# A change to a kernel

A Trainium2 kernel in raw Bass. Each change is traced through the code before it is run; then its result is given, and at the end why.

## The inputs

From the reference program:

~~~python
kernel_name = 'mk_flamingo_gated_d2_seqx_r8_927d6c'
~~~

The reference program's inputs, by name, type and shape:

~~~text
x: float32 [2, 512, 128]
ctx_1024: float32 [2, 154, 128]
g_xattn: float32 [2]
g_ffn: float32 [2]
L0_xattn_Wq: float32 [128, 1024]
L0_xattn_Wk: float32 [128, 1024]
L0_xattn_Wv: float32 [128, 1024]
L0_xattn_Wo: float32 [1024, 128]
L0_xattn_bo: float32 [128]
L0_xattn_q_gamma: float32 [64]
L0_xattn_q_beta: float32 [64]
L0_xattn_k_gamma: float32 [64]
L0_xattn_k_beta: float32 [64]
L0_ffn_w_router: float32 [8, 128]
L0_ffn_w_gate: float32 [256, 128]
L0_ffn_w_down: float32 [8, 128, 256]
L1_xattn_fm_w: float32 [8, 8]
L1_xattn_fm_b: float32 [8]
L1_xattn_fc_w: float32 [128, 256]
L1_xattn_fc_b: float32 [128]
L1_ffn_Wr: float32 [128, 8]
L1_ffn_br: float32 [8]
L1_ffn_W1: float32 [8, 128, 512]
L1_ffn_b1: float32 [8, 512]
L1_ffn_W2: float32 [8, 512, 128]
L1_ffn_b2: float32 [8, 128]
~~~

## The kernel

This version passes the check below. Parts that the changes do not touch are left out, as marked.

~~~python
from contextlib import ExitStack
import numpy as np
import concourse.bass as bass
from concourse import mybir
ALU = mybir.AluOpType
ACT = mybir.ActivationFunctionType
AX = mybir.AxisListType
F32 = mybir.dt.float32
F16 = mybir.dt.float16
BF16 = mybir.dt.bfloat16
U32 = mybir.dt.uint32
P = 128
B, N, D = 2, 512, 128
M = 154
KA, KC, KCP = 128, 26, 32
KW = KA + KCP
TB = N // P
T = B * TB
NH, HD = 16, 64
G = 4
NG = NH // G
GT = B * NG
EPS = 1e-5
# ... lines 24 to 26 left out
FD = 16
NB = (N * B + E1 * (P - 1)) // P
WS = 64.0
ROW = {}
# ... lines 31 to 35 left out
ROWS = _at
def build(nc, x_d, out_d, rows_d, ident_d, tri_d, ctx_d, wq_d, wk_d, wv_d, wo_d, fm_d,
          wgate_d, wdown_d, wrouter_d, fcw_d, wr_d, w1_d, b1_d, w2_d, b2_d):
    with ExitStack() as ctx:
        def sb(name, shape, dt=F32):
            return ctx.enter_context(nc.sbuf_tensor(name, shape, dt))
        def sem(name):
            return ctx.enter_context(nc.semaphore(name))
# ... lines 44 to 46 left out
        e32 = sb("e32", [P, G + 1, N])
        eh = sb("eh", [P, 2, G + 1, N], F16)
        el = sb("el", [P, 2, G + 1, N], F16)
        e_flat = e32[:].rearrange("p a b -> p (a b)")
        eh_flat = eh[:].rearrange("p z a b -> p (z a b)").bitcast(F32)
# ... lines 52 to 60 left out
        def row(name):
            a, b = ROW[name]
            return rows[:, a:b]
        ident16 = sb("ident16", [P, P], F16)
        identb = sb("identb", [P, P], BF16)
        big = sb("big", [P, 5 * 2048 + T * NH * P], F16)
        wsp = big[:, 0:5 * 2048].rearrange("p (i v n) -> p i v n", i=5, v=2)
        c16 = sb("c16", [P, 2, 2 * B * P], F16)
        th = sb("th", [P, 4])
        hmean = sb("hmean", [P, 2, NH])
# ... lines 71 to 79 left out
        km = work[:, 0:4096].rearrange("p (c h a d) -> p c h a d", c=2, h=NH, a=2)
        kT = sb("kT", [P, 2, B, NH, KW], F16)
        qn = work[:, 6144:8192].rearrange("p (z h d) -> p z h d", z=2, h=NH)
        qs = big[:, 5 * 2048:].rearrange("p (t h a d) -> p t h a d", t=T, h=NH, a=2)
        qT = sb("qT", [P, 3, G, N], F16)
        va = sb("va", [P, 2, B, NH, HD + 1], F16)
        vc = sb("vc", [P, 2, B, NH, HD + 1], F16)
        mx = sb("mx", [P, 2, TB, G])
        m12 = sb("m12", [P, 2, TB, 2, G], BF16)
        mT = sb("mT", [2 * G, 2, N], BF16)
        kf = e_flat[:, 0:2 * G * KW].rearrange("p (z h k) -> p z h k", z=2, h=G)
# ... lines 91 to 97 left out
        onesb = sb("onesb", [P, P], BF16)
        wgs = sb("wgs", [P, 2, F0], F16)
        fcs = sb("fcs", [P, 2, 2 * D], F16)
        gt = sb("gt", [P, 8, T, 8])
        g1 = sb("g1", [P, 4, T])
# ... lines 103 to 109 left out
        hs = work[:, 0:2048].rearrange("p (c n) -> p c n", c=2)
        hh0 = work[:, 2048:4096].bitcast(F16).rearrange("p (c v n) -> p c v n", c=2, v=2)
        yw = work[:, 4096:6144].rearrange("p (z e d) -> p z e d", z=2, e=E0)
        fk = stage[:, 4096:5120].rearrange("p (c h d) -> p c h d", c=2 * B, h=NH)
# ... lines 114 to 122 left out
        va1, vc1 = (v[:].rearrange("p v b h d -> p (v b h d)")[:, 0:B * NH * 3 * V1].bitcast(BF16)
                    .rearrange("p (b h a d) -> p b h a d", b=B, h=NH, a=3) for v in (va, vc))
        fms = sb("fms", [P, 2, D], F16)
        osum1 = work[:, 0:T * NH * 3 * V1].rearrange("p (t h d) -> p t h d", t=T, h=NH)
        os1 = stage[:, 0:T * NH * V1].rearrange("p (t h d) -> p t h d", t=T, h=NH)
# ... lines 128 to 146 left out
        xs_d = nc.dram_tensor("sorted_tokens", (NB * P, D), F32, kind="Internal").ap()
        ys_d = nc.dram_tensor("sorted_outputs", (NB * P, D), F32, kind="Internal").ap()
        ps = ctx.enter_context(nc.psum_tensor("ps", [P, 8, 512], F32))
# ... lines 150 to 245 left out
        def per_layer(name):
            return [sem(f"{name}{k}") for k in range(2)]
        s_qt = per_layer("queries_transposed")
        s_qea = per_layer("queries_out_act")
        s_qed = per_layer("queries_out_dve")
        s_s1 = per_layer("scores_for_max")
        s_mx = per_layer("maxima")
        s_ms = per_layer("maxima_split")
        s_mt = per_layer("maxima_transposed")
        s_md = per_layer("maxima_in_stacks")
        s_me = per_layer("maxima_out")
        s_s2 = per_layer("scores_a")
        s_s2c = per_layer("scores_c")
        s_e = per_layer("exps_a")
        s_ec = per_layer("exps_c")
        s_eha = per_layer("exps_hi_act")
        s_ehp = per_layer("exps_hi_pool")
        s_el = per_layer("exps_lo")
        s_pv = per_layer("weighted_values")
        s_pve = per_layer("weighted_values_out")
        s_on = sem("heads_normalised")
        s_ot = sem("heads_transposed")
# ... lines 268 to 273 left out
        s_bo = sem("bias_added")
        s_x = sem("residual_updated")
        JOBS = (("kv", 0), ("kv", 1), ("q", 0), ("q", 1), ("q", 2), ("q", 3), ("kv", 2), ("kv", 3),
                ("q", 4), ("q", 5), ("q", 6), ("q", 7))
        NJ = len(JOBS)
        KTJOB = (3, 4, 5, 6, 9, 10, 11, 12)
        PROJ = []
        for _n in range(NJ):
            kind, i = JOBS[_n]
            PROJ.append(("k" if kind == "kv" else "q", i))
            if _n and JOBS[_n - 1][0] == "kv":
                PROJ.append(("km", JOBS[_n - 1][1]))
            if kind == "kv":
                PROJ.append(("v", i))
        def job_of(what, i):
            return JOBS.index(("q" if what == "q" else "kv", i))
        def pair(n):
            b = 2 * (n % 3)
            return ps[:, b:b + 2, :]
        def pair_of(what, i):
            return pair(PROJ.index((what, i)))
        kT1 = kT[:].bitcast(BF16)
        q_stack = (qs.rearrange("p t h a d -> p t h (a d)"), qs1.rearrange("p t h a d -> p t h (a d)"))
        q_T = (qT[:], qT[:].bitcast(BF16))
        ident_q = (ident16, identb)
        QK = (P, 6 * FD)
        SCALE = (1.0, D ** -0.5)
        KPARTS = ((kT[:, 0], kT[:, 1]), (kT1[:, 0],))
        QM = (P - 1, 6 * FD)
        SK = (P, P)
        VW = (HD + 1, 3 * (FD + 1))
        osums = (osum, osum1)
        def pv_parts(k, b, h, c):
            if k == 0:
                v = vc if c else va
                return ((0, v[:, 0, b, h, :]), (0, v[:, 1, b, h, :]), (1, v[:, 0, b, h, :]))
            v = (vc1 if c else va1)[:, b, h].rearrange("p a d -> p (a d)")
            return ((0, v), (1, v[:, 0:2 * V1]))
        def groups():
            return range(-2, GT + 1)
        def where(g, j):
            return G * g + j, g // NG, G * (g % NG) + j
        MROWS = (1, 2)
        m_T = (mT[:].bitcast(F16), mT[:])
        m_1 = (m12[:].bitcast(F16), m12[:])
        def attention_pe(pe, k):
            qTk = q_T[k]
            def scores_for_max(g, j):
                i, b, h = where(g, j)
                if j == 0:
                    pe.wait_ge(s_qea[k], g + 1)
                if j == 2:
                    pe.wait_ge(s_qed[k], g + 1)
                for half in range(2):
                    if i:
                        pe.wait_ge(s_mx[k], 2 * (i - 1) + half + 1)
                    for u in range(2):
                        t = 2 * half + u
                        last = pe.matmul(ps[:, half, u * M:u * M + M], qTk[0:QK[k], g % 3, j, t * P:t * P + P],
                                         KPARTS[k][0][0:QK[k], b, h, 0:M], start=True, stop=True)
                    last.then_inc(s_s1[k], 1)
            def scores(g, j):
                i, b, h = where(g, j)
                if j == 0:
                    pe.wait_ge(s_md[k], 16 * MROWS[k] * (g + 1))
                if i >= 2:
                    pe.wait_ge(s_e[k], i - 1)
                n = len(KPARTS[k])
                for q, kk in enumerate(KPARTS[k]):
                    last = pe.matmul(ps[:, 2 + i % 2, :], kk[0:SK[k], b, h, 0:KA], qTk[0:SK[k], g % 3, j, :],
                                     start=(q == 0), stop=(q == n - 1))
                last.then_inc(s_s2[k], 1)
            def scores_c(g):
                if g:
                    pe.wait_ge(s_ec[k], g)
                n = len(KPARTS[k])
                for q, kk in enumerate(KPARTS[k]):
                    for j in range(G):
                        i, b, h = where(g, j)
                        last = pe.matmul(ps[KCP * j:KCP * j + KCP, 4, :], kk[0:SK[k], b, h, KA:KW],
                                         qTk[0:SK[k], g % 3, j, :], start=(q == 0), stop=(q == n - 1),
                                         tile_position=(0, KCP * j))
                last.then_inc(s_s2c[k], 1)
            def stacks_ready(b):
                if k == 0:
                    pe.wait_ge(s_ql, TB * (b + 1))
                    pe.wait_ge(s_kl, NG * (b + 1))
                else:
                    pe.wait_ge(s_qd, 3 * (b + 1))
                    pe.wait_ge(s_qa, 2 * (b + 1))
                    pe.wait_ge(s_qp, b + 1)
            def queries_in(g, half):
                if g % NG == 0 and half == 0:
                    stacks_ready(g // NG)
                if half:
                    pe.wait_ge(s_qea[k], g + 1)
                elif g:
                    pe.wait_ge(s_me[k], g)
                o = ps[:, 5, :].bitcast(BF16 if k else F16)
                for u in range(2):
                    h = G * (g % NG) + 2 * half + u
                    for t in range(TB):
                        last = pe.transpose(o[0:QK[k], u * N + t * P:u * N + t * P + P],
                                            q_stack[k][:, TB * (g // NG) + t, h, :], ident_q[k][:])
                last.then_inc(s_qt[k], 1)
            def times_values(g, j):
                i, b, h = where(g, j)
                if j == 0:
                    pe.wait_ge(s_el[k], (G + 1) * (g + 1))
                if i >= 2:
                    pe.wait_ge(s_pve[k], i - 1)
                for t in range(TB):
                    out = ps[:, 6 + i % 2, t * VW[k]:(t + 1) * VW[k]]
                    prods = []
                    for c, (slot, lo, hi) in enumerate(((j, 0, KA), (G, KCP * j, KCP * j + KC))):
                        for part, v in pv_parts(k, b, h, c):
                            prods.append(((eh, el)[part][lo:hi, g % 2, slot, t * P:t * P + P], v[lo:hi]))
                    for n, (w, v) in enumerate(prods):
                        last = pe.matmul(out[:, 0:v.shape[1]], w, v, start=(n == 0), stop=(n == len(prods) - 1))
                last.then_inc(s_pv[k], 1)
            def maxima_in(g):
                pe.wait_ge(s_ms[k], g + 1)
                pe.wait_ge(s_qed[k], g + 1)
                o = ps[:, 5, :].bitcast(BF16 if k else F16)
                for t in range(TB):
                    last = pe.transpose(o[0:MROWS[k] * G, t * P:t * P + P],
                                        m_1[k][:, g % 2, t, 0:MROWS[k]].rearrange("p a j -> p (a j)"), ident_q[k][:])
                last.then_inc(s_mt[k], 1)
            for it in groups():
                ahead, now, behind = 0 <= it + 1 < GT, 0 <= it < GT, 0 <= it - 1 < GT
                if ahead:
                    scores_for_max(it + 1, 1)
                if now:
                    scores(it, 0)
                if ahead:
                    scores_for_max(it + 1, 2)
                if now:
                    scores(it, 1)
                if ahead:
                    scores_for_max(it + 1, 3)
                if behind:
                    times_values(it - 1, 0)
                if now:
                    scores(it, 2)
                if ahead:
                    maxima_in(it + 1)
                if now:
                    scores_c(it)
                    scores(it, 3)
                if behind:
                    times_values(it - 1, 1)
                if it + 2 < GT:
                    queries_in(it + 2, 0)
                if behind:
                    times_values(it - 1, 2)
                if it + 2 < GT:
                    queries_in(it + 2, 1)
                    scores_for_max(it + 2, 0)
                if behind:
                    times_values(it - 1, 3)
        def queries_out(eng, k, g, half):
            o = ps[:, 5, :].bitcast(BF16 if k else F16)[0:QK[k], :].rearrange("p (u n) -> p u n", u=2)
            dst = q_T[k][0:QK[k], g % 3, 2 * half:2 * half + 2, :]
            eng.wait_ge(s_qt[k], 2 * g + half + 1)
            if half == 0:
                eng.activation(dst, o, ACT.Copy).then_inc(s_qea[k], 1)
            else:
                eng.tensor_copy(dst, o).then_inc(s_qed[k], 1)
        def maxima_to_stacks(sp, k, g):
            sp.wait_ge(s_me[k], g + 1)
            for a in range(MROWS[k]):
                sp.dma_start(q_T[k][QM[k] + a:QM[k] + a + 1, g % 3, :, :],
                             m_T[k][G * a:G * a + G, g % 2, :]).then_inc(s_md[k], 16)
        ORDER = (0, 1, 2, G, 3)
        def e32_free(eng, k, g, j):
            if g:
                eng.wait_ge(s_el[k], (G + 1) * (g - 1) + ORDER.index(j) + 1)
        def attention_act(act, k, beside=None):
            def exps(g, j):
                if k == 0 and g == 0 and j == 0:
                    act.wait_ge(s_kl, GT)
                i = G * g + j
                act.wait_ge(s_s2[k], i + 1)
                e32_free(act, k, g, j)
                act.activation(e32[:, j, :], ps[:, 2 + i % 2, :], ACT.Exp, scale=SCALE[k]).then_inc(s_e[k], 1)
            def exps_c(g):
                act.wait_ge(s_s2c[k], g + 1)
                e32_free(act, k, g, G)
                act.activation(e32[:, G, :], ps[:, 4, :], ACT.Exp, scale=SCALE[k]).then_inc(s_ec[k], 1)
            def values_out(g, j):
                i, b, h = where(g, j)
                act.wait_ge(s_pv[k], i + 1)
                act.activation(osums[k][:, TB * b:TB * b + TB, h, :],
                               ps[:, 6 + i % 2, 0:TB * VW[k]].rearrange("p (t d) -> p t d", t=TB),
                               ACT.Copy).then_inc(s_pve[k], 1)
            for it in groups():
                ahead, now, behind = 0 <= it + 1 < GT, 0 <= it < GT, 0 <= it - 1 < GT
                if now:
                    exps(it, 0)
                    exps(it, 1)
                    act.wait_ge(s_e[k], G * it + 1)
                    if it >= 2:
                        act.wait_ge(s_pv[k], G * (it - 1))
                    act.activation(eh[:, it % 2, 0, :], e32[:, 0, :], ACT.Copy).then_inc(s_eha[k], 1)
                if behind:
                    values_out(it - 1, 0)
                if now:
                    exps(it, 2)
                if ahead:
                    act.wait_ge(s_mt[k], it + 2)
                    if it >= 1:
                        act.wait_ge(s_md[k], 16 * MROWS[k] * it)
                    act.activation(m_T[k][0:MROWS[k] * G, (it + 1) % 2, :],
                                   ps[0:MROWS[k] * G, 5, :].bitcast(BF16 if k else F16)[:, 0:N],
                                   ACT.Copy).then_inc(s_me[k], 1)
                if now:
                    exps_c(it)
                    exps(it, 3)
                if it + 2 < GT:
                    queries_out(act, k, it + 2, 0)
                if behind:
                    values_out(it - 1, 1)
                if behind:
                    values_out(it - 1, 2)
                    values_out(it - 1, 3)
                if now and beside:
                    beside(it)
        def attention_pool(pool, k, beside=None):
            for g in range(GT):
                for j in ORDER[1:]:
                    if j == G:
                        pool.wait_ge(s_ec[k], g + 1)
                    else:
                        pool.wait_ge(s_e[k], G * g + j + 1)
                    if g >= 2:
                        pool.wait_ge(s_pv[k], G * (g - 1))
                    pool.tensor_scalar(eh[:, g % 2, j, :], e32[:, j, :], 1.0, 0.0, ALU.mult, ALU.add)\
                        .then_inc(s_ehp[k], 1)
                if beside:
                    beside(g)
        def attention_dve(dve, k, link):
            def lo(g):
                for n, j in enumerate(ORDER):
                    if n == 0:
                        dve.wait_ge(s_eha[k], g + 1)
                        if g >= 2:
                            dve.wait_ge(s_pv[k], G * (g - 1))
                    else:
                        dve.wait_ge(s_ehp[k], G * g + n)
                    dve.tensor_tensor(el[:, g % 2, j, :], e32[:, j, :], eh[:, g % 2, j, :], ALU.subtract)\
                       .then_inc(s_el[k], 1)
            def maxima(g, heads):
                for j in heads:
                    i = G * g + j
                    for half in range(2):
                        dve.wait_ge(s_s1[k], 2 * i + half + 1)
                        dve.tensor_reduce(mx[:, g % 2, 2 * half:2 * half + 2, j],
                                          ps[:, half, 0:2 * M].rearrange("p (u m) -> p u m", u=2),
                                          AX.X, ALU.max).then_inc(s_mx[k], 1)
            def maxima_split(g):
                dve.wait_ge(s_mx[k], 2 * G * (g + 1))
                if g >= 2:
                    dve.wait_ge(s_mt[k], g - 1)
                hi = m_1[k][:, g % 2, :, 0, :]
                if k == 0:
                    dve.tensor_copy(hi, mx[:, g % 2]).then_inc(s_ms[k], 1)
                else:
                    link(dve.tensor_copy(hi, mx[:, g % 2]))
                    dve.tensor_tensor(m_1[k][:, g % 2, :, 1, :], mx[:, g % 2], hi, ALU.subtract).then_inc(s_ms[k], 1)
            for it in groups():
                if 0 <= it + 1 < GT:
                    maxima(it + 1, range(1, G))
                    maxima_split(it + 1)
                if 0 <= it < GT:
                    lo(it)
                if it + 2 < GT:
                    maxima(it + 2, (0,))
                    queries_out(dve, k, it + 2, 1)
        on = qs_flat[:, 8192:12288].bitcast(F32)\
            .rearrange("p (z n) -> p z n", z=2)
        HCH = (NH * HD // P, NH * FD // P)
        oT = qs_flat[:, 12288:16384].rearrange("p (z l n) -> p z l n", z=2, l=2)
        def project_out_pe(pe, k, weights):
            C = HCH[k]
            for t in range(T + 1):
                if t < T:
                    if t % 2:
                        pe.wait_ge(s_onp, 4 * k + t // 2 + 1)
                    else:
                        pe.wait_ge(s_on, 4 * k + t // 2 + 1)
                    if t >= 2:
# ... lines 565 to 580 left out
        def project_out_act(act, k):
            C = HCH[k]
            for t in range(T):
                act.wait_ge(s_ot, T * k + t + 1)
                if t >= 2:
                    act.wait_ge(s_wo, T * k + t - 1)
                act.activation(oT[:, t % 2, 0, 0:C * P], ps[:, 2 * (t % 2):2 * (t % 2) + 2, :]
                               .rearrange("p a b -> p (a b)")[:, 0:C * P], ACT.Copy).then_inc(s_oh, 1)
        def normalised(eng, k, o, r, t):
            C, W = HCH[k], o.shape[3]
            if t >= 2:
                eng.wait_ge(s_ot, T * k + t - 1)
            return eng.tensor_tensor(on[:, t % 2, 0:C * P].rearrange("p (h d) -> p h d", d=W), o[:, t],
                                     r[:, t, :].unsqueeze(2).to_broadcast([P, NH, W]), ALU.mult)
        def project_out_pool(pool, k, o, r):
            pool.wait_ge(s_rs, k + 1)
            for t in range(1, T, 2):
                normalised(pool, k, o, r, t).then_inc(s_onp, 1)
        def project_out_dve(dve, k, o, r, midway):
            C = HCH[k]
# ... lines 601 to 613 left out
        def ln_pe(pe, k):
            for t in range(T):
                pe.wait_ge(s_xn, T * k + t + 1)
                pe.transpose(ps[:, 6 + t // 4, (t % 4) * P:(t % 4 + 1) * P], xn[:, t, :], ident[:]).then_inc(s_xt, 1)
        def halves(ap):
            return (ap[:, 0:N], ap[:, N:2 * N])
        def ln_act(act, k):
            for u in range(2):
                act.wait_ge(s_xt, T * k + TB * (u + 1))
                if k in (1, 3):
                    act.activation(halves(xnT)[u], ps[:, 6 + u, :], ACT.Copy).then_inc(s_xf, 1)
                if k < 3:
                    act.activation(halves(xh[:, 0, :])[u], ps[:, 6 + u, :], ACT.Copy).then_inc(s_xhi, 1)
        def ln_dve(dve, k):
            for u in range(2):
                dve.wait_ge(s_xhi, 2 * k + u + 1)
                dve.tensor_tensor(halves(xh[:, 1, :])[u], ps[:, 6 + u, :], halves(xh[:, 0, :])[u],
                                  ALU.subtract).then_inc(s_xlo, 1)
        def router_pe(pe, k):
            pe.wait_ge(s_xf, 2 * k + 2)
            pe.wait_ge(dma["small"], 5 * 16)
            for t in range(T):
                last = pe.matmul(ps[:, 5, t * 8:t * 8 + 8], xnT[:, t * P:t * P + P], wrt[:, k, :], start=True, stop=True)
            last.then_inc(s_rt, 1)
        DVE_TILES = (3, 5, 7)
        def x0_count(t):
            return sum(u not in DVE_TILES for u in range(t + 1))
        LG, EX, GA, MA, MB, KM, CO, TM = range(8)
        def wide(ap):
            return ap.unsqueeze(2).to_broadcast([P, T, 8])
        def iota():
            return rows[:, ROW["iota"][0]:ROW["iota"][1]].unsqueeze(1).to_broadcast([P, T, 8])
# ... lines 646 to 672 left out
        def gates_act(act, k):
            act.wait_ge(s_gm, k + 1)
            act.activation(gt[:, EX], gt[:, LG], ACT.Exp).then_inc(s_ge, 1)
        block = ctx.enter_context(nc.Block())
        @block.sync
        def _(sp):
# ... lines 679 to 693 left out
            sp.dma_start(fcf.rearrange("p (c d) -> p c d", d=D), fcw_d).then_inc(dma["fcw"], 16)
            for g in range(GT):
                maxima_to_stacks(sp, 0, g)
            sp.wait_ge(s_zqb, 1)
# ... lines 698 to 700 left out
            for e in range(E1):
                if e >= 2:
                    for g in range(3) if e == 2 else (e,):
                        maxima_to_stacks(sp, 1, g)
                    sp.wait_ge(s_wl, 2 * (e - 1))
# ... lines 706 to 708 left out
            for q in range(2):
                b0, b1 = 8 * q, min(8 * q + 8, NB)
                sp.dma_start(xs_rows[:, b0:b1, :], xs_d[b0 * P:b1 * P].rearrange("(b p) d -> p b d", p=P))\
                  .then_inc(s_xl[q], 16)
            for q in range(4):
                b0, b1 = 4 * q, min(4 * q + 4, NB)
                sp.wait_ge(s_ye, b1)
                sp.dma_start(ys_d[b0 * P:b1 * P].rearrange("(b p) d -> p b d", p=P), ys_rows[:, b0:b1, :])\
                  .then_inc(s_ys, 16)
            for u in range(2):
                sp.wait_ge(s_x, 6 + u)
                sp.dma_start(out_d.rearrange("(t p) d -> p t d", p=P)[:, TB * u:TB * u + TB],
                             x[:, TB * u:TB * u + TB]).then_inc(s_fin, 16)
            sp.wait_ge(s_fin, 32)
        def heads(ap):
            return ap.rearrange("p (h d) -> p h d", d=HD)
        def bc(ap, shape, axis):
            return ap.unsqueeze(axis).to_broadcast(shape)
        @block.vector
        def _(dve):
            links = [0]
            reciprocals = [0]
            def link(ins, to=None):
                if to is not None:
                    reciprocals[0] += 1
                    ins.then_inc(to, 1)
                    dve.wait_ge(to, reciprocals[0])
                    return
                links[0] += 1
                ins.then_inc(s_dve, 1)
                dve.wait_ge(s_dve, links[0])
            def rsqrt_newton(y, v, t):
                link(dve.tensor_tensor(t, y, y, ALU.mult))
                link(dve.scalar_tensor_tensor(out=t, in0=t, scalar=-0.5, in1=v, op0=ALU.mult, op1=ALU.mult))
                return dve.scalar_tensor_tensor(out=y, in0=t, scalar=1.5, in1=y, op0=ALU.add, op1=ALU.mult)
            def residual(k, u):
                dve.wait_ge(s_wo, T * k + TB * (u + 1))
                dve.wait_ge(s_bo, 2 * k + 2)
                xs = x[:, TB * u:TB * u + TB, :]
                dve.scalar_tensor_tensor(out=xs, in0=ps[:, 4 + u, :].rearrange("p (t d) -> p t d", t=TB),
                                         scalar=th[:, k:k + 1], in1=xs, op0=ALU.mult, op1=ALU.add).then_inc(s_x, 1)
                dve.wait_ge(s_x, 2 * k + u + 1)
                statistics_of(range(TB * u, TB * u + TB))
            def statistics_of(tiles, by_tile=False):
                for t in tiles:
                    if by_tile and t not in DVE_TILES:
                        dve.wait_ge(s_x0, x0_count(t))
                    i = dve.bn_stats(st[:, t, :], x[:, t, :])
                link(i)
                for t in tiles:
                    i = dve.bn_aggr(mv[:, t, :], st[:, t, :])
                if tiles[-1] == T - 1:
                    i.then_inc(s_mv, 1)
            def layernorm(k):
                dve.wait_ge(s_mv, k + 1)
                dve.tensor_scalar(lnv[:, 0, :], mv[:, :, 1], 1.0, EPS, ALU.mult, ALU.add).then_inc(s_lv, 1)
                dve.wait_ge(s_ly, k + 1)
                link(rsqrt_newton(lnv[:, 1, :], lnv[:, 0, :], lnv[:, 2, :]))
                for t in range(T):
                    dve.tensor_scalar(xn[:, t, :], x[:, t, :], mv[:, t, 0:1], lnv[:, 1, t:t + 1],
                                      ALU.subtract, ALU.mult).then_inc(s_xn, 1)
            def minus_means(w, i):
                link(dve.tensor_reduce(hmean[:, i, :], heads(w), AX.X, ALU.add, negate=True))
                return dve.tensor_scalar(hmean[:, i, :], hmean[:, i, :], 1.0 / HD, None, ALU.mult)
            def split_lo(w, k):
                dve.tensor_tensor(wsp[:, k, 1, :], w, wsp[:, k, 0, :], ALU.subtract).then_inc(s_wlo, 1)
# ... lines 775 to 780 left out
            L = HD - 1
# ... lines 782 to 804 left out
            def statistics(n):
                kind, i = JOBS[n]
                dst = ssk[:, 0, i, :] if kind == "kv" else ssq[:, 0, i, :]
                for half in range(2):
                    dve.wait_ge(s_sqr, 2 * n + half + 1)
                    hs = slice(half * NH // 2, (half + 1) * NH // 2)
                    last = dve.tensor_reduce(dst[:, hs], heads(sq[:, n % 2, :])[:, hs, :], AX.X, ALU.add)
                link(last)
                dve.tensor_scalar(dst, dst, 1.0 / HD, EPS, ALU.mult, ALU.add).then_inc(s_ss, 1)
            def normalised(n):
                kind, i = JOBS[n]
                dve.wait_ge(s_ry, n + 1)
                if kind == "kv":
# ... lines 818 to 820 left out
                    for half in range(2):
                        hs = slice(half * NH // 2, (half + 1) * NH // 2)
                        dve.wait_ge(s_proj, 2 * PROJ.index(("km", i)) + half + 1)
                        dve.tensor_tensor(km[:, i % 2, hs, 0, :], heads(pair_of("km", i)[:, half, :]),
                                          bc(ssk[:, 1, i, hs], [P, NH // 2, HD], 2), ALU.mult).then_inc(s_km, 1)
                else:
                    link(rsqrt_newton(ssq[:, 1, i, :], ssq[:, 0, i, :], ssq[:, 2, i, :]))
                    if i >= 2:
# ... lines 829 to 834 left out
            for n in range(NJ + 2):
# ... lines 836 to 844 left out
                if n < NJ and JOBS[n][0] == "kv":
                    c = JOBS[n][1]
                    dve.wait_ge(s_vh, c + 1)
                    v = vc if c % 2 else va
                    pv = pair_of("v", c).rearrange("p a (h d) -> p (a h) d", d=HD)
                    dve.tensor_tensor(v[:, 1, c // 2, :, 0:HD], pv, v[:, 0, c // 2, :, 0:HD],
# ... lines 851 to 855 left out
            attention_dve(dve, 0, link)
            dve.wait_ge(s_pve[0], B * NH)
            link(dve.reciprocal(rsum[:], osum[:, :, :, HD]), s_rs)
            project_out_dve(dve, 0, osum[:, :, :, 0:HD], rsum, lambda: residual(0, 0))
# ... lines 860 to 862 left out
            def hidden_lo(c):
                dve.wait_ge(s_h0, c + 1)
                dve.tensor_tensor(hh0[:, c, 1, :], hs[:, c, :], hh0[:, c, 0, :], ALU.subtract).then_inc(s_l0, 1)
# ... lines 866 to 877 left out
            for t in range(T):
# ... lines 879 to 900 left out
                if t == 3:
# ... lines 902 to 904 left out
                    for c in range(2 * B):
                        v = (vc1 if c % 2 else va1)[:, c // 2]
                        for part, slot in enumerate((0, 1, 4)):
                            last = dve.tensor_copy(v[:, :, part, 0:FD], ks[:, c, :, slot, :])
                    last.then_inc(s_kd, 1)
# ... lines 910 to 916 left out
            for b in range(B):
                ts = slice(TB * b, TB * b + TB)
                dve.wait_ge(s_qa, 2 * b + 1)
                link(dve.tensor_tensor(rq[:, ts], fq[:, ts], qs1[:, ts, :, 0, :], ALU.subtract))
# ... lines 921 to 924 left out
            attention_dve(dve, 1, link)
            dve.wait_ge(s_os, GT - 2)
            for g in (GT - 2, GT - 1):
                i, b, h = where(g, 0)
                dve.wait_ge(s_pve[1], G * (g + 1))
                for t in range(TB * b, TB * b + TB):
                    last = dve.tensor_reduce(os1[:, t, h:h + G], osum1[:, t, h:h + G].rearrange("p h (a d) -> p h d a", a=3),
                                             AX.X, ALU.add)
# ... lines 933 to 941 left out
            NBL, FIRST, BASE, END = range(4)
            def w8(ap, axis):
                return ap.unsqueeze(axis).to_broadcast([P, 8, 8])
            link(dve.tensor_tensor(e88[:], w8(total, 2), w8(row("k128"), 1), ALU.is_gt))
            link(dve.tensor_reduce(e8[:, NBL], e88[:], AX.X, ALU.add))
            link(dve.tensor_tensor(e88[:], w8(e8[:, NBL], 1), row("before").rearrange("p (a b) -> p a b", a=8), ALU.mult))
# ... lines 948 to 956 left out
            link(dve.tensor_reduce(bexp[:, 0], boh[:], AX.X, ALU.add))
            link(dve.tensor_scalar(bexp[:, 1], bexp[:, 0], float(E1 - 1), None, ALU.min))
            dve.tensor_copy(bexp_i[:], bexp[0:1, 1]).then_inc(s_be, 1)
            link(dve.tensor_tensor(boh[:], row("iota").unsqueeze(1).to_broadcast([P, NB, E1]),
# ... lines 961 to 973 left out
            for q in range(4):
                b0, b1 = 4 * q, min(4 * q + 4, NB)
                dve.wait_ge(s_bh, q + 1)
                dve.tensor_tensor(xsT[:, 1, b0 * P:b1 * P], ps[:, 6 + q % 2, 0:(b1 - b0) * P], xsT[:, 0, b0 * P:b1 * P],
# ... lines 978 to 983 left out
            for u in range(2):
                dve.wait_ge(s_yg[u], 16 * TB)
                dve.wait_ge(s_x, 5)
                xu = x[:, TB * u:TB * u + TB, :]
                dve.scalar_tensor_tensor(out=xu, in0=y_tok[:, TB * u:TB * u + TB, :], scalar=th[:, 3:4], in1=xu,
                                         op0=ALU.mult, op1=ALU.add).then_inc(s_x, 1)
        @block.gpsimd
        def _(pool):
# ... lines 992 to 997 left out
            def cast(dst, src):
                return pool.tensor_scalar(dst, src, 1.0, 0.0, ALU.mult, ALU.add)
# ... lines 1000 to 1050 left out
            def link(ins):
                links[0] += 1
                ins.then_inc(s_pool, 1)
                pool.wait_ge(s_pool, links[0])
            pool.wait_ge(dma["wgate"], 16)
            pool.wait_ge(dma["wdown"], 16)
            pool.wait_ge(s_qt[0], 2 * GT)
            wd_hi, wd_lo = (wds[:, w].rearrange("p c n -> p (c n)") for w in range(2))
            for w, hi, lo in ((wgf, wgs[:, 0, :], wgs[:, 1, :]), (wdf, wd_hi, wd_lo)):
# ... lines 1060 to 1084 left out
            for b in range(B):
                ts = slice(TB * b, TB * b + TB)
                pool.wait_ge(s_fq, 2 * b + 2)
                cast(qs1[:, ts, :, 1, :], fq[:, ts]).then_inc(s_qp, 1)
            def weights_lo(e):
                pool.wait_ge(s_wh, e + 1)
                for v in range(2):
                    pool.tensor_tensor(w1s[:, e, 1, 512 * v:512 * v + 512], w1f[:, e % 2, v, :],
                                       w1s[:, e, 0, 512 * v:512 * v + 512], ALU.subtract).then_inc(s_wl, 1)
            def parts_summed(g):
                i, b, h = where(g, 0)
                pool.wait_ge(s_pve[1], G * (g + 1))
                o3 = osum1[:, TB * b:TB * b + TB, h:h + G]
                o1 = os1[:, TB * b:TB * b + TB, h:h + G]
                link(pool.tensor_tensor(o1, o3[:, :, :, 0:V1], o3[:, :, :, V1:2 * V1], ALU.add))
                pool.tensor_tensor(o1, o1, o3[:, :, :, 2 * V1:3 * V1], ALU.add).then_inc(s_os, 1)
            def beside(g):
                if g >= 2:
                    parts_summed(g - 2)
                if g < GT - 1:
                    weights_lo(g)
            attention_pool(pool, 1, beside)
# ... lines 1107 to 1119 left out
            for t in range(T):
                pool.indirect_dma_start(out=y_tok[:, t, :], out_offset=None, in_=ys_d,
                                        in_offset=bass.IndirectOffsetOnAxis(ap=slots_i[:, t:t + 1], axis=0))\
                    .then_inc(s_yg[t // TB], 16)
        @block.scalar
        def _(act):
            links = [0]
            def link(ins):
                links[0] += 1
                ins.then_inc(s_act, 1)
                act.wait_ge(s_act, links[0])
            def rsqrt_first(y, v):
                link(act.activation(y, v, ACT.Ln))
                return act.activation(y, y, ACT.Exp, scale=-0.5)
# ... lines 1134 to 1137 left out
            act.wait_ge(dma["ctx"], 16)
            act.activation(c16[:, 0, :], ctxT.rearrange("p a b -> p (a b)"), ACT.Copy).then_inc(s_chi, 1)
            act.wait_ge(s_wc, 1)
            act.activation(wsp[:, 1, 0, :], wk, ACT.Copy).then_inc(s_whi, 1)
            act.wait_ge(dma["wv"], 16)
            act.activation(wsp[:, 3, 0, :], wv, ACT.Copy).then_inc(s_whi, 1)
            act.wait_ge(s_wkm, 2)
            act.activation(wsp[:, 2, 0, :], wkm, ACT.Copy).then_inc(s_whi, 1)
            for n in range(NJ + 2):
                if n < NJ:
                    kind, i = JOBS[n]
                    what = "k" if kind == "kv" else "q"
                    if n >= 2:
                        act.wait_ge(s_ss, n - 1)
# ... lines 1152 to 1155 left out
                if 0 <= n - 1 < NJ:
                    kind, i = JOBS[n - 1]
                    act.wait_ge(s_ss, n)
                    st_ = ssk if kind == "kv" else ssq
                    rsqrt_first(st_[:, 1, i, :], st_[:, 0, i, :]).then_inc(s_ry, 1)
                if n < NJ and JOBS[n][0] == "kv":
                    c = JOBS[n][1]
                    act.wait_ge(s_proj, 2 * (PROJ.index(("v", c)) + 1))
                    v = vc if c % 2 else va
                    pv = pair_of("v", c).rearrange("p a (h d) -> p (a h) d", d=HD)
                    act.activation(v[:, 0, c // 2, :, 0:HD], pv, ACT.Copy).then_inc(s_vh, 1)
                if n == 0:
                    act.wait_ge(s_wc, 2)
                    act.activation(wsp[:, 0, 0, :], wq, ACT.Copy).then_inc(s_whi, 1)
                    act.wait_ge(s_lv, 1)
                    rsqrt_first(lnv[:, 1, :], lnv[:, 0, :]).then_inc(s_ly, 1)
                if n == 1:
                    ln_act(act, 0)
                if 0 <= n - 2 < NJ and JOBS[n - 2][0] == "q":
                    t = JOBS[n - 2][1]
                    act.wait_ge(s_qn, 2 * (t + 1))
                    act.activation(qs[:, t, :, 0, 0:HD - 1], qn[:, t % 2, :, 0:HD - 1], ACT.Copy).then_inc(s_qh, 1)
                if n in KTJOB:
                    g = KTJOB.index(n)
# ... lines 1180 to 1187 left out
                    if g == 0:
                        act.wait_ge(s_zs, 16)
                    act.activation(kT[:, 0, b, h:h + G, :], kf[:, g % 2, :, :], ACT.Copy).then_inc(s_kh, 1)
                if n == NJ - 2:
                    act.wait_ge(dma["wo"], 16)
                    act.activation(wsp[:, 4, 0, :], wo, ACT.Copy).then_inc(s_whi, 1)
            attention_act(act, 0)
            project_out_act(act, 0)
            def layernorm(k):
                act.wait_ge(s_lv, k + 1)
                rsqrt_first(lnv[:, 1, :], lnv[:, 0, :]).then_inc(s_ly, 1)
                ln_act(act, k)
            layernorm(1)
            act.preload_act_table(ACT.Silu)
            for c in range(2):
# ... lines 1203 to 1205 left out
                act.wait_ge(s_hs, c + 1)
                act.activation(hh0[:, c, 0, :], hs[:, c, :], ACT.Copy).then_inc(s_h0, 1)
            act.preload_act_table_set("natural_log_exp_and_others")
            gates_act(act, 0)
# ... lines 1210 to 1213 left out
            for slot in (0, 2, 5):
                act.activation(ks[:, :, :, slot, :], fk, ACT.Copy).then_inc(s_ka, 1)
            act.wait_ge(s_kd, 1)
            for slot in (1, 3):
                act.activation(ks[:, :, :, slot, :], rk, ACT.Copy).then_inc(s_ka, 1)
            for g in range(GT):
                act.wait_ge(s_k1, g + 1)
                b, h = g // NG, G * (g % NG)
                act.activation(kT1[0:6 * FD, 0, b, h:h + G, :],
                               ps[:, 6 + g % 2, :].bitcast(BF16)[0:6 * FD, 0:G * KW].rearrange("p (h k) -> p h k", h=G),
                               ACT.Copy).then_inc(s_k1e, 1)
            act.wait_ge(s_k1, GT)
            act.activation(qT[QM[1]:P].bitcast(F32).rearrange("p z j n -> p (z j n)").rearrange("p (a n) -> p a n", n=P),
                           ident[QM[1]:P].unsqueeze(1).to_broadcast([P - QM[1], 3 * G * N // 2 // P, P]),
                           ACT.Copy, scale=0.0).then_inc(s_m1, 1)
            layernorm(2)
            act.wait_ge(s_zqb, 1)
            for b in range(B):
                ts = slice(TB * b, TB * b + TB)
                act.activation(fq[:, ts, :, 0:8], zq[:, ts], ACT.Exp).then_inc(s_fq, 1)
                act.activation(fq[:, ts, :, 8:16], zq[:, ts], ACT.Exp, scale=-1.0).then_inc(s_fq, 1)
                act.wait_ge(s_fq, 2 * b + 2)
                act.activation(qs1[:, ts, :, 0, :], fq[:, ts], ACT.Copy).then_inc(s_qa, 1)
                act.activation(qs1[:, ts, :, 4, :], fq[:, ts], ACT.Copy).then_inc(s_qa, 1)
            def weights_hi(e):
                act.wait_ge(dma_e[e % 2], 32 * (e // 2 + 1))
                act.activation(w1s[:, e, 0, :], w1f[:, e % 2].rearrange("p v n -> p (v n)"), ACT.Copy).then_inc(s_wh, 1)
            attention_act(act, 1, weights_hi)
            project_out_act(act, 1)
# ... lines 1243 to 1245 left out
            for q in range(4):
                b0, b1 = 4 * q, min(4 * q + 4, NB)
                act.wait_ge(s_bt, q + 1)
                act.activation(xsT[:, 0, b0 * P:b1 * P], ps[:, 6 + q % 2, 0:(b1 - b0) * P], ACT.Copy).then_inc(s_bh, 1)
            act.wait_ge(s_b1, 1)
            def block_out(b):
                act.wait_ge(s_y1, b + 1)
                act.activation(ys_rows[:, b, :], ps[:, 2 + b % 2, 0:D], ACT.Copy).then_inc(s_ye, 1)
            for b in range(NB):
                act.wait_ge(s_h1p, b + 1)
# ... lines 1256 to 1265 left out
        def _(pe):
# ... lines 1267 to 1269 left out
            def project(n, xs, k):
                for half in range(2):
                    banks_free(n - 3, half)
                    for i, (a, w) in enumerate(((0, 0), (0, 1), (1, 0))):
                        last = pe.matmul(pair(n)[:, half, :], xs[a], wsp[:, k, w, half * 512:half * 512 + 512],
                                         start=(i == 0), stop=(i == 2))
                    last.then_inc(s_proj, 1)
            def keys_transposed(g):
                b, h0 = g // NG, G * (g % NG)
                if g == 0:
                    pe.wait_ge(s_ones, 7)
                    pe.wait_ge(s_xlo, 2)
                else:
                    pe.wait_ge(s_kf, g)
                pe.wait_ge(s_km2, 2 * b + 2)
                for j in range(G):
                    for c, (w, at) in enumerate(((KA, 0), (KCP, KA))):
                        o = (j % 2) * KW + at
                        last = pe.transpose(ps[:, 6 + j // 2, o:o + w],
                                            km[0:w, c, h0 + j].rearrange("p a d -> p (a d)"), ident[0:w, 0:w])
                last.then_inc(s_kt, 1)
            def banks_free(n, half):
                if n < 0:
                    return
                what, i = PROJ[n]
                if what == "k":
                    pe.wait_ge(s_sqr, 2 * job_of(what, i) + half + 1)
                elif what == "km":
                    pe.wait_ge(s_km, 2 * i + half + 1)
                elif what == "v":
                    pe.wait_ge(s_vl, i + 1)
                else:
                    pe.wait_ge(s_qn, 2 * i + half + 1)
            pe.wait_ge(s_chi, 1)
            for n, (what, i) in enumerate(PROJ):
                if n == 0:
                    pe.wait_ge(s_wlo, 1)
# ... lines 1307 to 1309 left out
                if (what, i) == ("v", 0):
                    pe.wait_ge(s_wlo, 2)
                if (what, i) == ("q", TB):
                    pe.wait_ge(s_xlo, 2)
                if (what, i) == ("q", 0):
                    pe.wait_ge(s_xlo, 1)
                    pe.wait_ge(s_clo, 2)
                if what == "q":
                    project(n, [xh[:, j, i * P:i * P + P] for j in range(2)], 0)
                else:
                    project(n, [c16[:, j, i * P:i * P + P] for j in range(2)], {"k": 1, "km": 2, "v": 3}[what])
                if (what, i) == ("v", 1):
                    pe.wait_ge(s_coc, 1)
                    ln_pe(pe, 0)
                if what in "qv" and job_of(what, i) in KTJOB:
                    keys_transposed(KTJOB.index(job_of(what, i)))
            keys_transposed(GT - 1)
            pe.wait_ge(s_qn, 2 * T)
            pe.wait_ge(s_kf, GT)
            pe.wait_ge(s_ones, 6)
            pe.wait_ge(s_cst, 2)
# ... lines 1331 to 1333 left out
            HILO = ((0, 0), (0, 1), (1, 0))
# ... lines 1335 to 1337 left out
            for c in range(2):
                for u in range(2):
                    for i, (w, a) in enumerate(HILO):
                        last = pe.matmul(ps[:, 2 * c + u, :], wgs[:, w, c * P:(c + 1) * P],
                                         xh[:, a, u * 512:u * 512 + 512], start=(i == 0), stop=(i == 2))
                last.then_inc(s_hp, 1)
            router_pe(pe, 0)
            def positions():
                pe.wait_ge(s_mk, 1)
                for t in range(T):
                    for u in range(t + 1):
                        last = pe.matmul(ps[:, 4, t * 8:t * 8 + 8], trib[:] if u == t else onesb[:], maskb[:, u, :],
                                         start=(u == 0), stop=(u == t))
                last.then_inc(s_cum, 1)
                pe.wait_ge(s_fms, 1)
                for c in range(2 * B):
                    for i, (a, w) in enumerate(HILO):
                        last = pe.matmul(ps[:, 5, c * P:(c + 1) * P], c16[:, a, c * P:(c + 1) * P], fms[:, w, :],
                                         start=(i == 0), stop=(i == 2))
# ... lines 1357 to 1359 left out
            for t in range(T):
# ... lines 1361 to 1370 left out
                if t == 0:
                    positions()
            for g in range(GT):
                if g == 0:
                    pe.wait_ge(s_ka, 5)
# ... lines 1376 to 1379 left out
                for j in range(G):
                    for c, (w, at) in enumerate(((KA, 0), (KCP, KA))):
                        last = pe.transpose(o[0:6 * FD, j * KW + at:j * KW + at + w],
                                            ks[0:w, 2 * (g // NG) + c, G * (g % NG) + j].rearrange("p a d -> p (a d)"),
                                            identb[0:w, 0:w])
                last.then_inc(s_k1, 1)
            pe.wait_ge(s_k1e, GT)
            ln_pe(pe, 2)
            pe.wait_ge(s_xlo, 6)
# ... lines 1389 to 1418 left out
            def block_in(q):
                pe.wait_ge(s_xl[q // 2], 16)
                if q >= 2:
                    pe.wait_ge(s_bl, q - 1)
                for b in range(4 * q, min(4 * q + 4, NB)):
                    last = pe.transpose(ps[:, 6 + q % 2, (b % 4) * P:(b % 4 + 1) * P], xs_rows[:, b, :], ident[:])
                last.then_inc(s_bt, 1)
            def block_hidden(b):
                if b >= 2:
                    pe.wait_ge(s_h1, HC1 * (b - 1))
                for c in range(HC1):
                    for i, (v, a) in enumerate(HILO):
                        w = w1s[:, bass.ds(expert[b], 1), v, c * P:(c + 1) * P].rearrange("p a n -> p (a n)")
                        last = pe.matmul(ps[:, b % 2, c * P:(c + 1) * P], w, xsT[:, a, b * P:(b + 1) * P],
                                         start=(i == 0), stop=(i == 2))
                last.then_inc(s_h1p, 1)
            def block_output(b):
                pe.wait_ge(s_h1l, b + 1)
                if b >= 2:
                    pe.wait_ge(s_ye, b - 1)
                m = 0
                for c in range(HC1):
                    for a, v in HILO:
                        w = w1s[:, bass.ds(expert[b], 1), v, 512 + c * P:512 + (c + 1) * P].rearrange("p a n -> p (a n)")
                        last = pe.matmul(ps[:, 2 + b % 2, 0:D], hT[:, b % 4, a, c * P:(c + 1) * P], w,
                                         start=(m == 0), stop=(m == 3 * HC1 - 1))
                        m += 1
                last.then_inc(s_y1, 1)
# ... lines 1447 to 1456 left out
NAMES = ("rows", "ident", "tri", "ctx", "wq", "wk", "wv", "wo", "fm", "wgate", "wdown", "wrouter",
         "fcw", "wr", "w1", "b1", "w2", "b2")
def laid_out(i):
    f = {k: np.asarray(v) for k, v in i.items()}
    row = np.zeros((1, ROWS), np.float32)
    for name, v in (("bo", f["L0_xattn_bo"]), ("gq", f["L0_xattn_q_gamma"]), ("bq", f["L0_xattn_q_beta"]),
                    ("gk", f["L0_xattn_k_gamma"]), ("bk", f["L0_xattn_k_beta"]), ("gx", f["g_xattn"]),
                    ("gf", f["g_ffn"]), ("fmb", np.tile(f["L1_xattn_fm_b"], NH)), ("fcb", f["L1_xattn_fc_b"]),
# ... lines 1465 to 1486 left out
def kernel(**inputs):
    from concourse import bacc
    from concourse.bass_utils import run_bass_kernel_spmd
    nc = bacc.Bacc("TRN2", target_bir_lowering=False, num_devices=1)
    arrays = {k: np.ascontiguousarray(v) for k, v in laid_out(inputs).items()}
    aps = {k: nc.dram_tensor(k + "_in", v.shape, mybir.dt.from_np(v.dtype), kind="ExternalInput").ap()
           for k, v in arrays.items()}
    out = nc.dram_tensor("out", (B * N, D), F32, kind="ExternalOutput").ap()
    build(nc, aps["x"], out, *[aps[k] for k in NAMES])
    r = run_bass_kernel_spmd(nc, [{k + "_in": v for k, v in arrays.items()}], core_ids=[0])
    return r.results[0]["out"].reshape(B, N, D)
~~~

## The check

Each version is built for the chip and then run in the instruction-level simulator with its race detector on. The run must end, and the outputs must be finite and agree with the reference within bounds. A version can fail by a data race, a semaphore race, a deadlock, NaN or inf, wrong values, a read of memory that it has not written, or a refusal by the build. The simulator fills memory that was never written with NaN and refuses most reads of bytes that still belong to an earlier tile.

## Change 1, to the kernel above

~~~diff
--- before.py
+++ after.py
@@ -316,6 +316,8 @@
         MROWS = (1, 2)
         m_T = (mT[:].bitcast(F16), mT[:])
         m_1 = (m12[:].bitcast(F16), m12[:])
+        m_ps = tuple(ps[:, 6:8, :].bitcast(dt)[0:MROWS[k] * G, :, 2 * TB * (HD + 2):2 * TB * (HD + 2) + 2 * P]
+                     for k, dt in enumerate((F16, BF16)))
         def attention_pe(pe, k):
             qTk = q_T[k]
             def scores_for_max(g, j):
@@ -368,7 +370,7 @@
                 if half:
                     pe.wait_ge(s_qea[k], g + 1)
                 elif g:
-                    pe.wait_ge(s_me[k], g)
+                    pe.wait_ge(s_qed[k], g)
                 o = ps[:, 5, :].bitcast(BF16 if k else F16)
                 for u in range(2):
                     h = G * (g % NG) + 2 * half + u
@@ -393,10 +395,10 @@
                 last.then_inc(s_pv[k], 1)
             def maxima_in(g):
                 pe.wait_ge(s_ms[k], g + 1)
-                pe.wait_ge(s_qed[k], g + 1)
-                o = ps[:, 5, :].bitcast(BF16 if k else F16)
+                if g:
+                    pe.wait_ge(s_me[k], g)
                 for t in range(TB):
-                    last = pe.transpose(o[0:MROWS[k] * G, t * P:t * P + P],
+                    last = pe.transpose(m_ps[k][:, t // 2, (t % 2) * P:(t % 2) * P + P],
                                         m_1[k][:, g % 2, t, 0:MROWS[k]].rearrange("p a j -> p (a j)"), ident_q[k][:])
                 last.then_inc(s_mt[k], 1)
             for it in groups():
@@ -407,6 +409,8 @@
                     scores(it, 0)
                 if ahead:
                     scores_for_max(it + 1, 2)
+                if it + 2 < GT:
+                    queries_in(it + 2, 0)
                 if now:
                     scores(it, 1)
                 if ahead:
@@ -415,19 +419,18 @@
                     times_values(it - 1, 0)
                 if now:
                     scores(it, 2)
+                    scores_c(it)
                 if ahead:
                     maxima_in(it + 1)
                 if now:
-                    scores_c(it)
                     scores(it, 3)
                 if behind:
                     times_values(it - 1, 1)
                 if it + 2 < GT:
-                    queries_in(it + 2, 0)
+                    queries_in(it + 2, 1)
                 if behind:
                     times_values(it - 1, 2)
                 if it + 2 < GT:
-                    queries_in(it + 2, 1)
                     scores_for_max(it + 2, 0)
                 if behind:
                     times_values(it - 1, 3)
@@ -475,22 +478,22 @@
                     if it >= 2:
                         act.wait_ge(s_pv[k], G * (it - 1))
                     act.activation(eh[:, it % 2, 0, :], e32[:, 0, :], ACT.Copy).then_inc(s_eha[k], 1)
+                if it + 2 < GT:
+                    queries_out(act, k, it + 2, 0)
                 if behind:
                     values_out(it - 1, 0)
                 if now:
                     exps(it, 2)
+                    exps_c(it)
                 if ahead:
                     act.wait_ge(s_mt[k], it + 2)
                     if it >= 1:
                         act.wait_ge(s_md[k], 16 * MROWS[k] * it)
-                    act.activation(m_T[k][0:MROWS[k] * G, (it + 1) % 2, :],
-                                   ps[0:MROWS[k] * G, 5, :].bitcast(BF16 if k else F16)[:, 0:N],
+                    act.activation(m_T[k][0:MROWS[k] * G, (it + 1) % 2, :].rearrange("p (a n) -> p a n", a=2),
+                                   m_ps[k],
                                    ACT.Copy).then_inc(s_me[k], 1)
                 if now:
-                    exps_c(it)
                     exps(it, 3)
-                if it + 2 < GT:
-                    queries_out(act, k, it + 2, 0)
                 if behind:
                     values_out(it - 1, 1)
                 if behind:
~~~

### Trace

1. The diff, hunk by hunk.
   - New name `m_ps[k]`: `ps[:, 6:8, :]` bitcast to 16 bits, `MROWS[k] * G` partitions, two banks, 256 columns each.
   - `queries_in`, half 0: the wait becomes `s_qed[k]` ≥ g instead of `s_me[k]` ≥ g. Bank 5.
   - `maxima_in`: the `s_qed` wait goes, `s_me[k]` ≥ g comes for g > 0, and the target moves from bank 5 to banks 6 and 7.
   - PE loop: `queries_in(it + 2, 0)` moves after `scores_for_max(it + 1, 2)`, `scores_c` moves ahead of `maxima_in`, and `queries_in(it + 2, 1)` moves ahead of `times_values(it - 1, 2)`.
   - ACT loop: `queries_out` and `exps_c` come earlier, and the copy into `m_T` reads `m_ps[k]` through a two-part view.

2. Shapes of `m_ps`. The bitcast gives [128, 2, 1024]. The column start is 2·4·66 = 528 and the end is 784, in 16-bit units, so fp32 columns 264 to 391 of each bank. `times_values` fills TB·VW = 260 fp32 columns for k = 0 and 204 for k = 1. The byte ranges are disjoint. Transposes use `t // 2` as bank and `(t % 2) * P` as offset, so t = 0..3 fills (6,0), (6,128), (7,0), (7,128). The destination view "p (a n)" with a = 2 puts n = 256 in the same order. A transpose output keeps the input's 16-bit dtype, the runs are even and start on 4 bytes, and ACT may read 16-bit PSUM. Shapes and operands hold.

3. Does the lost `s_qed` wait let the DMA to row `QM` precede the DVE copy of half 1? `scores_for_max(g, 2)` has `pe.wait_ge(s_qed[k], g + 1)` and stands ahead of `maxima_in(g)` on PE. The transpose's `s_mt`, ACT's `s_me` and the DMA follow from it. ACT's half-0 copy is also ordered, because `scores_for_max(g, 0)` waits `s_qea` ≥ g + 1. The order is kept.

4. Bank 5 now holds queries only. `queries_in(g, 0)` waits `s_qed` ≥ g, which is DVE's read of half 1 of group g-1, and that half was transposed only after `s_qea` ≥ g. Half 1 waits `s_qea` ≥ g + 1. Every reader is finished before a write. The destination slot g % 3 equals that of group g-3; its `scores` and `scores_c` stand in the PE trip it = g-3, ahead of `queries_in(g, 0)` in trip g-2, and matmuls complete in program order. The slot is free.

5. Can the new order deadlock? GT = 8.
   - Trip -2: queries 0, `scores_for_max(0, 0)`; ACT and DVE copy queries 0.
   - Trip -1: `scores_for_max(0, 1)`, (0, 2), `queries_in(1, 0)` with `s_qed` ≥ 1 already met, (0, 3), `maxima_in(0)` with no `s_me` wait, `queries_in(1, 1)`. ACT does `queries_out(1, 0)`, then the `m_T` copy of 0.
   - Trip 3: PE reaches `queries_in(5, 0)` with `s_qed` ≥ 5, already waited by `scores_for_max(4, 2)`. ACT does exps 12 and 13, `eh`, `queries_out(5, 0)`, `values_out(2, 0)`, exps 14, `exps_c(3)`, then `s_mt` ≥ 5. PE issues `scores_c(3)` before `maxima_in(4)`, and `maxima_in(4)` needs `s_ms` ≥ 5, which DVE gives ahead of `lo(3)`.
   - Trips 6, 7 and 8 skip queries; trips 7 and 8 also skip maxima.
   No cycle appears.

6. Who else touches banks 6 and 7 around `maxima_in`? PE trip it: `times_values(it - 1, 0)` writes bank 6 + i % 2 with i = 4(it-1), so bank 6, and raises `s_pv`. ACT's `values_out(it - 1, 0)` waits `s_pv` ≥ i + 1, then reads bank 6 on all partitions. PE then goes through `scores(it, 2)`, `scores_c(it)` and `maxima_in(it + 1)`, whose first transpose writes bank 6.

7. Question: does any wait place that bank-6 write after ACT's read? For it = 3, i = 8 for the values.
   - `scores(3, 2)` is index 14 and waits `s_e` ≥ 13, that is `exps(3, 0)`, ahead of `values_out(2, 0)` on ACT.
   - `scores_c(3)` waits `s_ec` ≥ 3, that is `exps_c(2)`, from the trip before.
   - `maxima_in(4)` waits `s_ms` ≥ 5, a DVE count that follows maxima of group 4, and `s_me` ≥ 4, the copy in trip 2.
   None follows `values_out(2, 0)`, whose count is `s_pve` ≥ 9. So PE's write to bank 6 and ACT's read of bank 6 are unordered. They share quadrant 0, since the transposes write partitions 0 to 3 (k = 0) or 0 to 7 (k = 1).

8. The other direction. ACT's copy into `m_T` reads `m_ps` across banks 6 and 7 after `s_mt` ≥ it + 2. PE next issues `scores(3, 3)`, index 15, waiting `s_e` ≥ 14 (`exps(3, 1)`), then `times_values(2, 1)`, i = 9, writing bank 7 and waiting `s_pve` ≥ 8, which is `values_out(1, 3)` of trip 2. Neither count comes after the `m_T` copy; `s_me` is next awaited by `maxima_in(5)`. PE may write bank 7 while ACT reads it. `times_values(2, 2)` into bank 6 waits `s_pve` ≥ 9, and `values_out(2, 0)` precedes the copy on ACT, so it leaves the copy unordered as well; only `queries_in(5, 1)` with `s_qea` ≥ 6 stands between, and `queries_out(5, 0)` also precedes the copy.

9. Do disjoint columns excuse this? The Trainium skill's PSUM page states that TensorE writing and ScalarE reading one bank × quadrant at once raises a collision even at disjoint columns, and that software must guard by bank × quadrant. The removed arrangement held that discipline: bank 5 was handed over through `s_qed`, `s_mt` and `s_me`. First reach of the fault: trip it = 1, where `behind` is first true; in trip 0 there are no values.

10. Accumulation bits: `times_values` opens and closes each group without a transpose between, and each group starts with `start=True`, so the bits cleared in banks 6 and 7 harm no sum. Values stay right when no collision is modelled.

11. Weighing: queries, DMA order, shapes and waits close. The unordered PE and ACT accesses to banks 6 and 7 hold on every trip from 1 to 6. The forecast is a PSUM bank conflict between the maxima transposes or value matmuls and ACT's reads; the remaining doubt is whether the check judges by bank or only by bytes.

Verdict before the run: it fails with a data race (chance of passing: 23 in 100).

### Result

The version failed with a data race.

~~~text
PsumBankConflict: PSUM bank conflict (core 0): Activation READ(ps) and the earlier PE WRITE(ps) both use PSUM bank 6, partitions 0-31, and nothing orders them: the earlier instruction is PE instruction #361 and engine Activation is only synchronized with PE instructions through #349.
Prior Instruction I-3342 :  PE Matmult out=[dt.float16@ps_set+6800:[[8192, 4], [1, 128]]] in=[dt.float16@ident16_set:[[128, 128], [1, 128]], dt.float16@m12_set+8:[[64, 128], [1, 4]]] start_tensor_calc=True stop_tensor_calc=True is_transpose=True tile_size=(128, 32) tile_position=(0, 0) 
Current Instruction I-2146 : ACT Activation wait:S[weighted_values0]>=1 out=[dt.float32@work_set:[[8320, 128], [1040, 4], [1, 65]]] in=[dt.float32@ps_set+3072:[[4096, 128], [1, 260]], 0, 1, 0] func=ActivationFunctionType.Copy  update:S[weighted_values_out0]++1
~~~

## Trying a fix

Step 7 found this. PE #361 is the t = 1 transpose of `maxima_in(2)` in bank 6 (ps+6800, m12+8); the waiting read, weighted_values0 ≥ 1, is `values_out(0, 0)`. The transposes need an `s_pve` wait; step 8's reverse direction needs `s_me` before `times_values(it - 1, 1)`.

~~~diff
--- before.py
+++ after.py
@@ -383,4 +383,6 @@
                 if j == 0:
                     pe.wait_ge(s_el[k], (G + 1) * (g + 1))
+                if j == 1 and g + 2 < GT:
+                    pe.wait_ge(s_me[k], g + 3)
                 if i >= 2:
                     pe.wait_ge(s_pve[k], i - 1)
@@ -396,4 +398,6 @@
             def maxima_in(g):
                 pe.wait_ge(s_ms[k], g + 1)
+                if g >= 2:
+                    pe.wait_ge(s_pve[k], G * (g - 2) + 1)
                 if g:
                     pe.wait_ge(s_me[k], g)
~~~

`values_out(it - 1, 0)` stands before the `m_T` copy on ACT and needs only values PE has already issued, so `s_pve` ≥ G * (g - 2) + 1 closes without a cycle. `s_me` ≥ g + 3 needs `maxima_in(g + 2)`, also already issued. In trip 1, `times_values(0, 0)` follows the earlier copies through `s_md`. The remaining risk is a conflict in banks 6 and 7 with left-out code at the start of the second attention. Chance of passing: 87 in 100.

The patched version passed the check.

The run confirms that the two waits together satisfy the check; neither hunk was tested alone, and the patched version was not run on a chip. The patch cures the fault in both directions and keeps the transposes in banks 6 and 7. Among the overlaps it gives up are the maxima transposes with `values_out(it - 1, 0)`, and the `m_T` copy with `times_values(it - 1, 1)`.

## Why change 1 failed

The rule is bank × quadrant, stated by the message and by the Trainium skill's PSUM page.

A run on the chip can go wrong too: that page measures PE-write against ScalarE-read collisions at disjoint columns as an error with wrong data when they overlap in time. In the original kernel bank 5 was handed over through `s_qt`, `s_qea`, `s_qed`, `s_mt` and `s_me`, and banks 6 and 7 through `s_pv` and `s_pve`.

The trace in hindsight. Step 7 decided it, and step 9 placed the first reach in trip 1. Step 11's doubt, bank or bytes, is settled: the checker judges by bank and partition range.

Step 8's second fault, the `m_T` copy against later value matmuls, was not reported for the failing version, which stopped first. The patched version orders that pair too, so no run showed the second fault alone. The verdict used no left-out lines.

To carry over. When a PSUM result moves into spare columns of a bank that another engine also evacuates, check that waits order every cross-engine pair on that bank and quadrant in both directions; disjoint columns do not separate them.
